# A change to a kernel

A Trainium2 kernel in Tile for eight cores. Each change is traced through the code before it is run; then its result is given, and at the end why.

## The inputs

From the reference program:

~~~python
kernel_name = 'mk_macaron_d1_jaxref_r8_72aaf0'
_drawn_inputs = setup_float32
def setup_float32(seed: int=0):
    np.random.seed(seed)
    _w = jnp.asarray
    def _L0_attn_setup():
        import jax, jax.numpy as jnp
        import numpy as np
        N_HEADS = 16
        ROPE_BASE = 10000.0
        def _rope(x):
            B, L, H, Dh = x.shape
            half = Dh // 2
            inv_freq = 1.0 / ROPE_BASE ** (jnp.arange(0, half, dtype=jnp.float32) / half)
            ang = jnp.arange(L, dtype=jnp.float32)[:, None] * inv_freq[None, :]
            cos = jnp.concatenate([jnp.cos(ang), jnp.cos(ang)], axis=-1).astype(x.dtype)
            sin = jnp.concatenate([jnp.sin(ang), jnp.sin(ang)], axis=-1).astype(x.dtype)
            cos = cos[None, :, None, :]
            sin = sin[None, :, None, :]
            x1, x2 = (x[..., :half], x[..., half:])
            rot = jnp.concatenate([-x2, x1], axis=-1)
            return x * cos + rot * sin
        key = jax.random.key(0)
        k1, k2, k3 = jax.random.split(key, 3)
        B, L, D = (2, 256, 128)
        x = jax.random.normal(k1, (B, L, D), dtype=jnp.float32)
        w_qkv = jax.random.normal(k2, (3 * D, D), dtype=jnp.float32) * D ** (-0.5)
        w_out = jax.random.normal(k3, (D, D), dtype=jnp.float32) * D ** (-0.5)
        return {'x': x, 'w_qkv': w_qkv, 'w_out': w_out}
    _L0_attn_in = _L0_attn_setup()
    def _L0_ffn_setup():
        import jax, jax.numpy as jnp
        import numpy as np
        B, S, D, E, F = (2, 256, 128, 14, 256)
        key = jax.random.key(0)
        k = jax.random.split(key, 4)
        h = jax.random.normal(k[0], (B, S, D), dtype=jnp.float32)
        router_w = jax.random.normal(k[1], (D, E), dtype=jnp.float32) * 0.02
        w1 = jax.random.uniform(k[2], (E, D, F), dtype=jnp.float32, minval=-1.0, maxval=1.0) * float(np.sqrt(6.0 / D))
        w2 = jax.random.uniform(k[3], (E, F, D), dtype=jnp.float32, minval=-1.0, maxval=1.0) * float(np.sqrt(6.0 / F))
        b1 = jnp.zeros((E, F), dtype=jnp.float32)
        b2 = jnp.zeros((E, D), dtype=jnp.float32)
        return {'h': h, 'router_w': router_w, 'w1': w1, 'b1': b1, 'w2': w2, 'b2': b2}
    _L0_ffn_in = _L0_ffn_setup()
    _d = {'L0_attn_x': _L0_attn_in['x'], 'L0_attn_w_qkv': _L0_attn_in['w_qkv'], 'L0_attn_w_out': _L0_attn_in['w_out'], 'L0_ffn_router_w': _L0_ffn_in['router_w'], 'L0_ffn_w1': _L0_ffn_in['w1'], 'L0_ffn_b1': _L0_ffn_in['b1'], 'L0_ffn_w2': _L0_ffn_in['w2'], 'L0_ffn_b2': _L0_ffn_in['b2']}
    _x0 = _d['L0_attn_x']
    _d['L0_attn_x'] = jax.random.normal(jax.random.fold_in(jax.random.key(0), 1), (4, 1024, 128), dtype=_x0.dtype)
    del _x0
    return _d
def setup_float32(seed=0):
    import zlib
    import numpy as np
    out = dict(_drawn_inputs(seed))
    spreads = {'L0_ffn_b1': (0.0, 0.711), 'L0_ffn_b2': (0.0, 0.684)}
    factors = {}
    for name, (base, spread) in spreads.items():
        noise = np.random.default_rng([zlib.crc32(name.encode()), seed]).standard_normal(out[name].shape)
        drawn = base * np.exp(spread * noise) if base else spread * noise
        out[name] = jnp.asarray(drawn.astype(out[name].dtype))
    for name, factor in factors.items():
        out[name] = (out[name] * factor).astype(out[name].dtype)
    return out
def setup_inputs():
    return {k: jnp.asarray(v).astype(jnp.bfloat16) for k, v in setup_float32(0).items()}
~~~

## The kernel

This version passes the check below.

~~~python
from functools import partial
import numpy as np
import ml_dtypes
import concourse.tile as tile
from concourse import mybir
import concourse.bass as bass
from concourse.libnrt import (
    PhysicalAddress,
    get_dma_mask_from_physical,
    logical_to_physical_core_id,
)
BF = mybir.dt.bfloat16
F32 = mybir.dt.float32
U32 = mybir.dt.uint32
AF = mybir.ActivationFunctionType
OP = mybir.AluOpType
ENG = mybir.EngineType
NE = 14
SCALE = 8.0 ** -0.5
def input_shard_spec():
    return {"L0_attn_x": (("core_a", "core_b"), "hbm", None)}
def _tables():
    p = np.arange(128)
    d = p % 8
    inv = 1.0 / 10000.0 ** (np.arange(4, dtype=np.float32) / 4.0)
    ang = np.arange(1024, dtype=np.float32)[:, None] * inv[None, :].astype(np.float32)
    perm = (4 * np.arange(128)[None, :] + np.arange(4)[:, None]).reshape(-1)
    perm = np.concatenate([perm, 512 + perm])
    c, s = np.cos(ang)[perm], np.sin(ang)[perm]
    cos = c[:, d % 4].T
    sin = s[:, d % 4].T
    tab = np.zeros((2, 128, 1024), np.float32)
    for h in range(2):
        tab[h, :, :512] = cos[:, h * 512 : h * 512 + 512]
        tab[h, :, 512:] = sin[:, h * 512 : h * 512 + 512]
    cf = np.zeros((128, 160), np.float32)
    cf[:, :14] = np.arange(14)[None, :]
    for j in range(4):
        cf[:, 14 + j] = ((p % 32) // 8 == j).astype(np.float32)
    cf[:, 18:22] = -0.5
    cf[:, 22] = np.e
    cf[:, 32:160] = np.eye(128)
    cb = np.eye(128).astype(np.float32)
    sel = np.zeros((NE, NE, 128), np.float32)
    for e in range(NE):
        sel[e, e, :] = 1.0
    bf = ml_dtypes.bfloat16
    blob = np.concatenate([cf.view(bf), cb.astype(bf)], axis=1)
    return tab.astype(bf), blob, sel.astype(bf)
def kernel(tc, ins, outs):
    nc = tc.nc
    x_in, out = ins["L0_attn_x"], outs[0]
    tab_np, cb_np, sel_np = _tables()
    tab_d = nc.inline_tensor(tab_np, name="rope_tab")
    cb_d = nc.inline_tensor(cb_np, name="const_bf16")
    sel_d = nc.inline_tensor(sel_np, name="const_sel")
    pid = nc.sync.partition_id()
    with (
        tc.sbuf_pool(name="const", bufs=1) as cp,
        tc.sbuf_pool(name="work", bufs=2) as wp,
        tc.sbuf_pool(name="probs", bufs=6) as prp,
        tc.psum_pool(name="ps", bufs=1) as pp,
    ):
        x0 = cp.tile([128, 4, 128], BF, name="x0")
        nc.sync.dma_start(out=x0[:], in_=x_in[0].rearrange("(p t) d -> p t d", t=4))
        cblob = cp.tile([128, 448], BF, name="cblob")
        nc.scalar.dma_start(out=cblob[:], in_=cb_d[:, :])
        w1 = cp.tile([128, NE, 256], BF, name="w1")
        nc.sync.dma_start(out=w1[:], in_=ins["L0_ffn_w1"][:, :, :].rearrange("e d f -> d e f"))
        rw = cp.tile([128, NE], BF, name="rw")
        nc.scalar.dma_start(out=rw[:], in_=ins["L0_ffn_router_w"][:, :])
        sel = cp.tile([NE, NE, 128], BF, name="sel")
        nc.scalar.dma_start(out=sel[:], in_=sel_d[:, :, :])
        bias = cp.tile([NE, 384], BF, name="bias")
        wq = cp.tile([128, 4, 128], BF, name="wq")
        nc.scalar.dma_start(
            out=wq[:, :3], in_=ins["L0_attn_w_qkv"][:, :].rearrange("(c p) d -> p c d", p=128)
        )
        nc.scalar.dma_start(out=wq[:, 3], in_=ins["L0_attn_w_out"][:, :])
        w2 = cp.tile([128, NE, 2, 128], BF, name="w2")
        nc.sync.dma_start(
            out=w2[:], in_=ins["L0_ffn_w2"][:, :, :].rearrange("e (p c) d -> p e c d", c=2)
        )
        tab = cp.tile([128, 1024], BF, name="tab")
        nc.sync.dma_start(
            out=tab[:], in_=tab_d[bass.ds(pid % 2, 1), :, :].rearrange("o p f -> p (o f)")
        )
        cf = cblob[:, :320].bitcast(F32)
        ident = cblob[:, 320:448]
        identf = cf[:, 32:160]
        iota = cf[:, :NE]
        neghalf = cf[:, 18:22]
        w1v = w1[:].rearrange("d e (f c) -> d e c f", c=2)
        b1v = bias[:, :256].rearrange("e (f c) -> e c f", c=2)
        b2v = bias[:, 256:]
        warm = cp.tile([128, 512], BF, name="warm")
        nc.vector.memset(warm[:], 0.0)
        def keep_warm(k, tag="acc"):
            pz = pp.tile([128, 512], F32, tag=tag, name="pz")
            for _ in range(k):
                nc.tensor.matmul(pz[:], warm[:, :128], warm[:], start=True, stop=True)
        vaug = cp.tile([128, 8, 4, 4, 32], BF, name="vaug")
        vflat = vaug[:].rearrange("p k i (w jj) c -> p k (i w) jj c", jj=2)
        nc.gpsimd.memset(vaug[:, :4], 0.0)
        nc.vector.memset(vaug[:, 4:], 0.0)
        nc.gpsimd.dma_start(out=bias[:, :256], in_=ins["L0_ffn_b1"][:, :])
        nc.gpsimd.dma_start(out=bias[:, 256:], in_=ins["L0_ffn_b2"][:, :])
        wT = cp.tile([128, 6, 128], BF, name="wT")
        def prep_weights():
            pw = pp.tile([128, 4, 128], BF, tag="o", name="pw")
            for c in range(4):
                nc.tensor.transpose(pw[:, c], wq[:, c], ident)
            nc.scalar.copy(wT[:, :4], pw[:])
            for c in range(2):
                src = wT[:, c].rearrange("p (h t u) -> p h t u", t=2, u=4)
                dst = wT[:, 4 + c].rearrange("p (h t u) -> p h t u", t=2, u=4)
                nc.gpsimd.tensor_scalar(dst[:, :, 0], src[:, :, 1], -1.0, 1.0, op0=OP.mult, op1=OP.mult)
                nc.gpsimd.tensor_copy(dst[:, :, 1], src[:, :, 0])
        relaxed = [False]
        busy = set()
        def layernorm(xs, T):
            st = wp.tile([128, T, 6], F32, tag=f"st{T}", name="st")
            mv = wp.tile([128, T, 2], F32, tag=f"mv{T}", name="mv")
            for t in range(T):
                nc.vector.bn_stats(st[:, t], xs[:, t])
            for t in range(T):
                nc.vector.bn_aggr(mv[:, t], st[:, t])
            ve = wp.tile([128, T], F32, tag=f"ve{T}", name="ve")
            nc.vector.tensor_scalar(ve[:], mv[:, :, 1], 1e-5, None, op0=OP.add)
            rs = wp.tile([128, T], F32, tag=f"rs{T}", name="rs")
            nc.gpsimd.tensor_tensor(rs[:], ve[:], neghalf[:, :T], op=OP.pow)
            yield
            if relaxed[0]:
                yield
            h = wp.tile([128, T, 128], BF, tag=f"h{T}", name="h")
            for t in range(T):
                nc.vector.tensor_scalar(
                    h[:, t], xs[:, t], mv[:, t, 0:1], rs[:, t : t + 1], op0=OP.subtract, op1=OP.mult
                )
            return h
        def transposed(h, T, key):
            ps = pp.tile([128, T, 128], BF, tag="m", name="psT")
            for t in range(T):
                nc.tensor.transpose(ps[:, t], h[:, t], ident)
            hT = wp.tile([128, T * 128], BF, tag=f"hT{key}", name="hT")
            nc.vector.tensor_copy(hT[:], ps[:].rearrange("p t n -> p (t n)"))
            return hT
        def front(xs, T, use_act):
            n = T * 128
            h = yield from layernorm(xs, T)
            yield
            hT = transposed(h, T, f"f{T}")
            yield
            lg = pp.tile([128, T, 16], F32, tag="m", name="lg")
            for t in range(T):
                nc.tensor.matmul(lg[:, t, :NE], hT[:, t * 128 : t * 128 + 128], rw[:], start=True, stop=True)
            ls = wp.tile([128, T, NE], F32, tag=f"ls{T}", name="ls")
            nc.vector.tensor_copy(ls[:], lg[:, :, :NE])
            mx = wp.tile([128, T, 8], F32, tag=f"mx{T}", name="mx")
            ix = wp.tile([128, T, 8], U32, tag=f"ix{T}", name="ix")
            oh = wp.tile([128, T, NE], BF, tag=f"oh{T}", name="oh")
            for t in range(T):
                nc.vector.max(mx[:, t], ls[:, t])
            for t in range(T):
                nc.vector.max_index(ix[:, t], mx[:, t], ls[:, t])
            ixf = wp.tile([128, T], F32, tag=f"ixf{T}", name="ixf")
            nc.vector.tensor_copy(ixf[:], ix[:, :, 0])
            for t in range(T):
                nc.vector.tensor_scalar(oh[:, t], iota, ixf[:, t : t + 1], None, op0=OP.is_equal)
            yield
            if relaxed[0]:
                yield
            po = pp.tile([NE, n], BF, tag="m", name="po")
            for t in range(T):
                nc.tensor.transpose(po[:, t * 128 : t * 128 + 128], oh[:, t], ident)
            ohT = wp.tile([NE, n], BF, tag=f"ohT{T}", name="ohT")
            nc.vector.tensor_copy(ohT[:], po[:])
            yield
            sh = wp.tile([128, T, NE], F32, tag=f"sh{T}", name="sh")
            nc.gpsimd.tensor_tensor(
                sh[:], ls[:], mx[:, :, 0:1].to_broadcast([128, T, NE]), op=OP.subtract
            )
            ex = wp.tile([128, T, NE], F32, tag=f"ex{T}", name="ex")
            if use_act:
                nc.scalar.activation(ex[:], sh[:], AF.Exp)
            else:
                nc.gpsimd.tensor_tensor(
                    ex[:], cf[:, 22:23].unsqueeze(1).to_broadcast([128, T, NE]), sh[:], op=OP.pow
                )
            return hT[:], ohT[:], ex
        def gate(ex, T):
            sm = wp.tile([128, T], F32, tag=f"sm{T}", name="sm")
            nc.vector.reduce_sum(sm[:], ex[:], axis=mybir.AxisListType.X)
            gw = wp.tile([128, T], F32, tag=f"gw{T}", name="gw")
            nc.vector.reciprocal(gw[:], sm[:])
            nc.vector.tensor_scalar(gw[:], gw[:], 0.5, None, op0=OP.mult)
            return gw
        def masks_by_dma(ohT, T):
            n = T * 128
            M = wp.tile([128, NE, n], BF, tag=f"M{T}", name="M")
            dr = tc.dram_tile([NE, n], BF)
            nc.sync.dma_start(out=dr[:, :], in_=ohT)
            nc.sync.dma_start(
                out=M[:].rearrange("p e n -> p (e n)"),
                in_=dr.rearrange("e n -> (e n)").unsqueeze(0).to_broadcast([128, NE * n]),
            )
            return M
        def moe_up(T, hT, ohT, M, hid_tag, per, lead=2):
            n = T * 128
            xm = wp.tile([128, NE, n], BF, tag=f"xm{T}", name="xm")
            hid = pp.tile([128, 2, n], F32, tag=hid_tag, name="hid")
            busy.add(hid_tag)
            by_pe = M is None
            if by_pe:
                M = wp.tile([128, NE, n], BF, tag=f"M{T}", name="M")
            chunks = [range(e0, min(e0 + per, NE)) for e0 in range(0, NE, per)]
            def prepare(es):
                ee = slice(es[0], es[-1] + 1)
                if by_pe:
                    pm = pp.tile([128, per, n], F32, tag="S", name="pm", bufs=2)
                    for e in es:
                        nc.tensor.matmul(pm[:, e - es[0]], sel[:, e], ohT, start=True, stop=True)
                    nc.scalar.copy(M[:, ee], pm[:, : len(es)])
                nc.vector.tensor_tensor(
                    xm[:, ee], M[:, ee], hT.unsqueeze(1).to_broadcast([128, len(es), n]), op=OP.mult
                )
            def up(es):
                for e in es:
                    for c in range(2):
                        nc.tensor.matmul(
                            hid[:, c], w1v[:, e, c], xm[:, e], start=(e == 0 and c == 0), stop=False,
                            skip_group_check=True,
                        )
            fill = by_pe and T == 2
            for k in range(min(lead, len(chunks))):
                prepare(chunks[k])
                if fill:
                    keep_warm(2 + 2 * k)
                    yield
            yield
            for k in range(len(chunks)):
                if k + lead < len(chunks):
                    prepare(chunks[k + lead])
                up(chunks[k])
                yield 1
            for c in range(2):
                nc.tensor.matmul(hid[:, c], b1v[:, c], ohT, start=False, stop=(c == 1), skip_group_check=True)
            return hid, M
        def moe_gelu(hid, T):
            g = wp.tile([128, 2, T * 128], BF, tag=f"g{T}", name="g")
            nc.scalar.activation(g[:], hid[:], AF.Gelu)
            busy.discard("hid")
            return g
        def moe_down(xs, T, res, ohT, ex, M, g, on_act):
            n = T * 128
            gm = wp.tile([128, NE, 2, n], BF, tag=f"gm{T}", name="gm")
            po2 = pp.tile([128, n], F32, tag="o", name="po2")
            busy.add("o")
            step = 2 if T == 2 else 4
            chunks = [range(e0, min(e0 + step, NE)) for e0 in range(0, NE, step)]
            def masked(es):
                ee, ne = slice(es[0], es[-1] + 1), len(es)
                nc.vector.tensor_tensor(
                    gm[:, ee],
                    M[:, ee].unsqueeze(2).to_broadcast([128, ne, 2, n]),
                    g[:].unsqueeze(1).to_broadcast([128, ne, 2, n]),
                    op=OP.mult,
                )
            masked(chunks[0])
            yield
            for k, es in enumerate(chunks):
                if k + 1 < len(chunks):
                    masked(chunks[k + 1])
                for e in es:
                    for c in range(2):
                        first = e == 0 and c == 0
                        if T == 1:
                            nc.tensor.matmul(po2[:], gm[:, e, c], w2[:, e, c], start=first, stop=False)
                        else:
                            nc.tensor.matmul(po2[:], w2[:, e, c], gm[:, e, c], start=first, stop=False)
                if k + 1 < len(chunks):
                    yield 1
            gw = gate(ex, T)
            if T == 1:
                nc.tensor.matmul(po2[:], ohT, b2v, start=False, stop=True)
                nc.vector.scalar_tensor_tensor(
                    res[:, 0], po2[:], gw[:, 0:1], xs[:, 0], op0=OP.mult, op1=OP.add
                )
                busy.discard("o")
                return
            nc.tensor.matmul(po2[:], b2v, ohT, start=False, stop=True)
            yield 1
            oT = wp.tile([128, n], BF, tag=f"oT{T}", name="oT")
            if on_act:
                nc.scalar.copy(oT[:], po2[:])
            else:
                nc.vector.tensor_copy(oT[:], po2[:])
            busy.discard("o")
            yield
            pb = pp.tile([128, T, 128], BF, tag="m", name="pb")
            for t in range(T):
                nc.tensor.transpose(pb[:, t], oT[:, t * 128 : t * 128 + 128], ident)
            for t in range(T):
                nc.vector.scalar_tensor_tensor(
                    res[:, t], pb[:, t], gw[:, t : t + 1], xs[:, t], op0=OP.mult, op1=OP.add
                )
        def run(g):
            while True:
                try:
                    next(g)
                except StopIteration as s:
                    return s.value
        x1 = cp.tile([128, 4, 128], F32, name="x1")
        qm = cp.tile([128, 4, 512], BF, name="qm")
        kvo = [cp.tile([128, 512], BF, name=f"kvo{g}") for g in range(2)]
        kvr = [cp.tile([128, 512], BF, name=f"kvr{g}") for g in range(2)]
        def qkv(g):
            ts = slice(2 * g, 2 * g + 2)
            h2 = yield from layernorm(x1[:, ts], 2)
            yield
            hT = transposed(h2, 2, "a")
            yield
            pq = pp.tile([128, 2, 256], F32, tag="S", name="pq", bufs=2)
            pr = pp.tile([128, 2, 256], F32, tag="S", name="pr", bufs=2)
            for rot, t in ((4, pr), (0, pq)):
                for c in range(2):
                    nc.tensor.matmul(t[:, c], wT[:, (1 - c) + rot], hT[:], start=True, stop=True)
            pv = pp.tile([128, 2, 128], F32, tag="m", name="pv")
            for t in range(2):
                nc.tensor.matmul(pv[:, t], hT[:, t * 128 : t * 128 + 128], wT[:, 2], start=True, stop=True)
            rot = pr
            if g == 0:
                rot = wp.tile([128, 2, 256], BF, tag="rot", name="rot", bufs=1)
                nc.scalar.copy(rot[:], pr[:])
            nc.scalar.copy(kvo[g][:, 256:], pv[:].rearrange("p t d -> p (t d)"))
            yield
            s = slice(g * 256, g * 256 + 256)
            cos, sin = tab[:, s], tab[:, 512 + g * 256 : 768 + g * 256]
            a = wp.tile([128, 2, 256], BF, tag="ra", name="ra")
            b = wp.tile([128, 2, 256], BF, tag="rb", name="rb")
            nc.vector.tensor_tensor(a[:], pq[:], cos.unsqueeze(1).to_broadcast([128, 2, 256]), op=OP.mult)
            nc.vector.tensor_tensor(b[:], rot[:], sin.unsqueeze(1).to_broadcast([128, 2, 256]), op=OP.mult)
            nc.vector.tensor_tensor(kvo[g][:, :256], a[:, 0], b[:, 0], op=OP.add)
            q = wp.tile([128, 256], BF, tag="q", name="q")
            nc.vector.tensor_tensor(q[:], a[:, 1], b[:, 1], op=OP.add)
            for j in range(4):
                nc.vector.tensor_scalar(qm[:, j, s], q[:], cf[:, 14 + j : 15 + j], None, op0=OP.mult)
        def expand_v(src, slot):
            v = src[:, 256:].rearrange("p (t iw jj d) -> p t iw jj d", t=2, iw=8, jj=2)
            for jj in range(2):
                nc.gpsimd.tensor_copy(
                    vflat[:, 2 * slot : 2 * slot + 2, :, jj, 16 * jj : 16 * jj + 8], v[:, :, :, jj]
                )
        def phys(logical):
            return PhysicalAddress.from_phys(logical_to_physical_core_id(logical))
        def hop(arm, rank):
            base = arm.logical - arm.logical % 8
            dst = phys(base + rank)
            return dst, get_dma_mask_from_physical(arm.pa.phys, dst.phys)
        def exchange(g):
            with tc.collective(
                replica_groups=[list(range(8))], shared_outs=[kvr[g][:]], sems=1, stream=f"x{g}"
            ) as cc:
                (rs,) = cc.sems
                for arm in tc.SwitchCoreId([ENG.Pool], n=128):
                    dst, mask = hop(arm, arm.logical % 8 ^ 1)
                    cc.remote_dma(
                        kvr[g][:], kvo[g][:], remote_sem=rs, pid=dst.pnc, routing_id=dst.rid,
                        dma_engine_mask=mask,
                    )
                    cc.wait_inc(rs, mask.bit_count(), acquire=[kvr[g][:]])
        def both(main, side):
            side = list(side)
            for _ in main:
                for g in list(side):
                    try:
                        next(g)
                    except StopIteration:
                        side.remove(g)
            return side
        def alternate(*gens):
            both(gens[0], gens[1:])
            for g in gens[1:]:
                run(g)
        class Result:
            def __init__(self, g):
                self.g, self.v = g, None
            def __iter__(self):
                self.v = yield from self.g
        def dummy(func):
            d = wp.tile([128, 1], F32, tag="dummy", name="dummy")
            nc.scalar.activation(d[:], cf[:, 22:23], func)
        order = tc.manual_schedule(engines={ENG.PE, ENG.Activation, ENG.DVE})
        order.__enter__()
        ts = [slice(0, 2), slice(2, 4)]
        dummy(AF.Gelu)
        keep_warm(9)
        fr = [Result(front(x0[:, ts[g]], 2, False)) for g in range(2)]
        f0, f1 = (iter(f) for f in fr)
        next(f0)
        next(f1)
        for jj in range(2):
            nc.vector.memset(vflat[:, :, :, jj, 16 * jj + 8 : 16 * jj + 9], 1.0)
        next(f0)
        next(f0)
        keep_warm(3)
        next(f1)
        next(f0)
        keep_warm(1)
        next(f1)
        keep_warm(2)
        next(f0)
        run(f0)
        hT0, ohT0, ex0 = fr[0].v
        w0 = Result(moe_up(2, hT0, ohT0, None, "hid", 4))
        i0 = iter(w0)
        next(i0)
        next(f1)
        next(i0)
        next(i0)
        next(i0)
        next(f1)
        run(f1)
        hT1, ohT1, ex1 = fr[1].v
        M1 = masks_by_dma(ohT1, 2)
        run(i0)
        hid0, M0 = w0.v
        g0 = moe_gelu(hid0, 2)
        prep_weights()
        d0 = moe_down(x0[:, ts[0]], 2, x1[:, ts[0]], ohT0, ex0, M0, g0, True)
        for _ in range(9):
            next(d0)
        u1 = Result(moe_up(2, hT1, ohT1, M1, "acc", 2))
        i1 = iter(u1)
        def second():
            hid1, _ = u1.v
            g1 = moe_gelu(hid1, 2)
            dummy(AF.Exp)
            yield
            yield from moe_down(x0[:, ts[1]], 2, x1[:, ts[1]], ohT1, ex1, M1, g1, False)
            yield from send(1)
        def send(g):
            yield from qkv(g)
            expand_v(kvo[g], 2 * g)
            exchange(g)
            expand_v(kvr[g], 2 * g + 1)
        sec = second()
        first = send(0)
        next(i1)
        next(i1)
        run(d0)
        next(first)
        next(i1)
        next(i1)
        next(first)
        next(first)
        next(i1)
        next(first)
        run(i1)
        next(sec)
        keep_warm(6, "o")
        run(first)
        x2 = cp.tile([128, 4, 128], F32, name="x2")
        xo = cp.tile([128, 4, 128], BF, name="xo")
        kts = []
        for g in range(2):
            for src in (kvo[g], kvr[g]):
                kts += [src[:, :128], src[:, 128:256]]
        side = []
        load = [0]
        def attention(blocks):
            pend = None
            for t0, T, done in blocks:
                QB = T * 128
                nk = 512 // QB
                qs = slice(t0 * 128, t0 * 128 + QB)
                acc = None
                for k0 in range(0, 8, nk):
                    for j in range(4):
                        pts = []
                        for ih in range(2):
                            sp = pp.tile([128, 2, nk, QB], F32, tag="S", name="sp", bufs=2)
                            for kk in range(nk):
                                for i2 in range(2):
                                    i = ih * 2 + i2
                                    r = slice(32 * i, 32 * i + 32)
                                    nc.tensor.matmul(
                                        sp[:, i2, kk], kts[k0 + kk][r], qm[r, j, qs], start=True, stop=True
                                    )
                            pt = prp.tile([128, 2, nk, QB], BF, tag="pt", name="pt")
                            nc.scalar.activation(pt[:], sp[:], AF.Exp, scale=SCALE)
                            pts.append(pt)
                            if ih == 0:
                                yield
                        if pend:
                            pend()
                        if acc is None:
                            acc = pp.tile([128, 2, QB], F32, tag="acc", name="acc")
                        pend = partial(weigh, acc, pts, k0, j, nk, t0, T, done)
                        yield
            pend()
        def weigh(acc, pts, k0, j, nk, t0, T, done):
            last = k0 + nk == 8 and j == 3
            for kk in range(nk):
                for i in range(4):
                    r = slice(32 * i, 32 * i + 32)
                    nc.tensor.matmul(
                        acc[r, j // 2], vaug[:, k0 + kk, i, j], pts[i // 2][:, i % 2, kk],
                        start=(k0 == 0 and kk == 0 and j == 0), stop=last and kk == nk - 1,
                        skip_group_check=True,
                    )
            if last:
                of = wp.tile([128, 2, T * 128], F32, tag=f"of{T}", name="of")
                nc.vector.tensor_copy(of[:], acc[:])
                side.append(chain(normalise(of, t0, T), done))
        def normalise(of, t0, T):
            yield
            pt_ = pp.tile([128, T, 2, 128], F32, tag="m", name="ptT")
            for t in range(T):
                for w in range(2):
                    nc.tensor.transpose(pt_[:, t, w], of[:, w, t * 128 : t * 128 + 128], identf)
            rc = wp.tile([128, T, 2, 8], F32, tag=f"rc{T}", name="rc")
            nc.vector.reciprocal(rc[:], pt_[:].rearrange("p t w (h c) -> p t w h c", c=16)[:, :, :, :, 8])
            ot = wp.tile([128, T, 128], BF, tag=f"ot{T}", name="ot")
            for t in range(T):
                pt5 = pt_[:, t].rearrange("p w (i jj c) -> p w i jj c", i=4, jj=2)
                o5 = ot[:, t].rearrange("p (i w jj d) -> p i w jj d", i=4, w=2, jj=2)
                rc5 = rc[:, t].rearrange("p w (i jj) -> p w i jj", jj=2)
                for w in range(2):
                    nc.vector.tensor_tensor(
                        o5[:, :, w], pt5[:, w, :, :, :8],
                        rc5[:, w].unsqueeze(3).to_broadcast([128, 4, 2, 8]), op=OP.mult,
                    )
            yield
            pa = pp.tile([128, T, 128], BF, tag="m", name="pa")
            for t in range(T):
                nc.tensor.transpose(pa[:, t], ot[:, t], ident)
            at = wp.tile([128, T, 128], BF, tag=f"at{T}", name="at")
            nc.vector.tensor_copy(at[:], pa[:])
            yield
            pj = pp.tile([128, T, 128], F32, tag="m", name="pj")
            for t in range(T):
                nc.tensor.matmul(pj[:, t], at[:, t], wT[:, 3], start=True, stop=True)
            nc.vector.tensor_tensor(x2[:, t0 : t0 + T], pj[:], x1[:, t0 : t0 + T], op=OP.add)
        def ffn2_up(t0, T):
            hT, ohT, ex = yield from front(x2[:, t0 : t0 + T], T, True)
            M = masks_by_dma(ohT, T)
            for _ in range(5):
                yield
            hid, _ = yield from moe_up(T, hT, ohT, M, "hid", 2 * (3 - T))
            yield
            return hid, M, ohT, ex
        def ffn2_down(t0, T, hid, M, ohT, ex):
            g = moe_gelu(hid, T)
            yield
            s = slice(t0, t0 + T)
            yield from moe_down(x2[:, s], T, xo[:, s], ohT, ex, M, g, False)
        def early():
            hid, M, ohT, ex = yield from ffn2_up(0, 2)
            yield from ffn2_down(0, 2, hid, M, ohT, ex)
            yield
            gather(0)
        def last():
            hT, ohT, ex = yield from front(x2[:, 3:4], 1, False)
            hid, M = yield from moe_up(1, hT, ohT, None, "acc", 8)
            g = moe_gelu(hid, 1)
            yield
            yield from moe_down(x2[:, 3:4], 1, xo[:, 3:4], ohT, ex, M, g, False)
        def down_mid():
            yield from ffn2_down(2, 1, *mid.v)
        def chain(*gens):
            for g in gens:
                yield from g
        allx = [cp.tile([128, 7, 256], BF, name=f"allx{p}") for p in range(2)]
        outv = out[:, :, :].rearrange("b (h p t) d -> p (b h) (t d)", h=2, t=4)
        def gather(p):
            xof = xo[:, 2 * p : 2 * p + 2].rearrange("p t d -> p (t d)")
            cols = slice(256 * p, 256 * p + 256)
            with tc.collective(
                replica_groups=[list(range(8))], shared_outs=[allx[p][:]], sems=1, stream=f"gather{p}"
            ) as cc:
                (rs,) = cc.sems
                for arm in tc.SwitchCoreId([ENG.Pool], n=128):
                    rank = arm.logical % 8
                    if rank != 0:
                        dst, mask = hop(arm, 0)
                        cc.remote_dma(
                            allx[p][:, rank - 1], xof, remote_sem=rs, pid=dst.pnc, routing_id=dst.rid,
                            dma_engine_mask=mask,
                        )
                    else:
                        cc.wait_entry_barrier(synchronizes=[])
                        base = arm.logical
                        tot = 0
                        for r in range(1, 8):
                            tot += get_dma_mask_from_physical(phys(base + r).phys, arm.pa.phys).bit_count()
                        cc.wait_inc(rs, tot, acquire=[allx[p][:]])
            if p == 0:
                nc.gpsimd.dma_start(out=outv[:, 0, cols], in_=xof)
                nc.gpsimd.dma_start(out=outv[:, 1:8, cols], in_=allx[p][:])
            else:
                nc.sync.dma_start(out=outv[:, 0, cols], in_=xof)
                nc.sync.dma_start(out=outv[:, 1:5, cols], in_=allx[p][:, :4])
                nc.scalar.dma_start(out=outv[:, 5:8, cols], in_=allx[p][:, 4:])
        relaxed[0] = True
        def blank():
            for p in range(2):
                nc.vector.memset(allx[p][:], 0.0)
                yield
        mid = Result(ffn2_up(2, 1))
        side.append(chain(sec, blank()))
        for _ in attention([(0, 2, early()), (2, 1, iter(mid)), (3, 1, last())]):
            load[0] = 0
            for g in list(side):
                if load[0] < 1:
                    try:
                        load[0] += next(g) or 0
                    except StopIteration:
                        side.remove(g)
            free = {"o", "hid"} - busy
            if load[0] < 1 and free:
                keep_warm(1, min(free))
        relaxed[0] = False
        end = side.pop()
        alternate(end, chain(*side, down_mid()))
        order.__exit__(None, None, None)
        gather(1)
~~~

## The check

Each version is built for the chip and then run in the instruction-level simulator with its race detector on. The run must end, and the outputs must be finite and agree with the reference within bounds. A version can fail by a data race, a semaphore race, a deadlock, NaN or inf, wrong values, a read of memory that it has not written, or a refusal by the build. The simulator fills memory that was never written with NaN and refuses most reads of bytes that still belong to an earlier tile. Tile gives a tile its slot at its first write; tiles of one tag take their slots in the order in which the code first writes them, while other ready work may be reordered; a deadlock over slots is found when the kernel is built.

## Change 1, to the kernel above

~~~diff
--- before.py
+++ after.py
@@ -195,24 +195,19 @@
             nc.vector.reciprocal(gw[:], sm[:])
             nc.vector.tensor_scalar(gw[:], gw[:], 0.5, None, op0=OP.mult)
             return gw
-        def masks_by_dma(ohT, T):
+        def masks_by_dma(M, ohT, T):
             n = T * 128
-            M = wp.tile([128, NE, n], BF, tag=f"M{T}", name="M")
             dr = tc.dram_tile([NE, n], BF)
             nc.sync.dma_start(out=dr[:, :], in_=ohT)
-            nc.sync.dma_start(
-                out=M[:].rearrange("p e n -> p (e n)"),
-                in_=dr.rearrange("e n -> (e n)").unsqueeze(0).to_broadcast([128, NE * n]),
-            )
-            return M
-        def moe_up(T, hT, ohT, M, hid_tag, per, lead=2):
+            nc.sync.dma_start(out=M, in_=dr.unsqueeze(0).to_broadcast([128, NE, n]))
+        def hidden(T, tag):
+            busy.add(tag)
+            return pp.tile([128, 2, T * 128], F32, tag=tag, name="hid")
+        def masks(T):
+            return wp.tile([128, NE, T * 128], BF, tag=f"M{T}", name="M")
+        def moe_up(T, hT, ohT, M, hid, per, lead=2, by_pe=False):
             n = T * 128
             xm = wp.tile([128, NE, n], BF, tag=f"xm{T}", name="xm")
-            hid = pp.tile([128, 2, n], F32, tag=hid_tag, name="hid")
-            busy.add(hid_tag)
-            by_pe = M is None
-            if by_pe:
-                M = wp.tile([128, NE, n], BF, tag=f"M{T}", name="M")
             chunks = [range(e0, min(e0 + per, NE)) for e0 in range(0, NE, per)]
             def prepare(es):
                 ee = slice(es[0], es[-1] + 1)
@@ -237,22 +232,30 @@
                 if fill:
                     keep_warm(2 + 2 * k)
                     yield
-            yield
             for k in range(len(chunks)):
+                yield 1
                 if k + lead < len(chunks):
                     prepare(chunks[k + lead])
                 up(chunks[k])
-                yield 1
+            yield
             for c in range(2):
                 nc.tensor.matmul(hid[:, c], b1v[:, c], ohT, start=False, stop=(c == 1), skip_group_check=True)
-            return hid, M
         def moe_gelu(hid, T):
             g = wp.tile([128, 2, T * 128], BF, tag=f"g{T}", name="g")
             nc.scalar.activation(g[:], hid[:], AF.Gelu)
             busy.discard("hid")
             return g
-        def moe_down(xs, T, res, ohT, ex, M, g, on_act):
+        def moe_down(xs, T, res, ohTs, exs, M, g, on_act):
             n = T * 128
+            per = T // len(ohTs)
+            def bias2():
+                for u, ohT in enumerate(ohTs):
+                    s = slice(u * per * 128, (u + 1) * per * 128)
+                    a = (ohT, b2v) if T == 1 else (b2v, ohT)
+                    nc.tensor.matmul(po2[:, s], *a, start=False, stop=True, skip_group_check=True)
+            def gates():
+                gs = [gate(ex, per) for ex in exs]
+                return [gs[t // per][:, t % per : t % per + 1] for t in range(T)]
             gm = wp.tile([128, NE, 2, n], BF, tag=f"gm{T}", name="gm")
             po2 = pp.tile([128, n], F32, tag="o", name="po2")
             busy.add("o")
@@ -267,29 +270,26 @@
                     op=OP.mult,
                 )
             masked(chunks[0])
-            yield
             for k, es in enumerate(chunks):
+                yield 1
                 if k + 1 < len(chunks):
                     masked(chunks[k + 1])
                 for e in es:
                     for c in range(2):
                         first = e == 0 and c == 0
                         if T == 1:
-                            nc.tensor.matmul(po2[:], gm[:, e, c], w2[:, e, c], start=first, stop=False)
+                            nc.tensor.matmul(po2[:], gm[:, e, c], w2[:, e, c], start=first, stop=False, skip_group_check=True)
                         else:
-                            nc.tensor.matmul(po2[:], w2[:, e, c], gm[:, e, c], start=first, stop=False)
-                if k + 1 < len(chunks):
-                    yield 1
-            gw = gate(ex, T)
+                            nc.tensor.matmul(po2[:], w2[:, e, c], gm[:, e, c], start=first, stop=False, skip_group_check=True)
+            gw = gates()
+            bias2()
             if T == 1:
-                nc.tensor.matmul(po2[:], ohT, b2v, start=False, stop=True)
                 nc.vector.scalar_tensor_tensor(
-                    res[:, 0], po2[:], gw[:, 0:1], xs[:, 0], op0=OP.mult, op1=OP.add
+                    res[:, 0], po2[:], gw[0], xs[:, 0], op0=OP.mult, op1=OP.add
                 )
                 busy.discard("o")
                 return
-            nc.tensor.matmul(po2[:], b2v, ohT, start=False, stop=True)
-            yield 1
+            yield
             oT = wp.tile([128, n], BF, tag=f"oT{T}", name="oT")
             if on_act:
                 nc.scalar.copy(oT[:], po2[:])
@@ -302,7 +302,7 @@
                 nc.tensor.transpose(pb[:, t], oT[:, t * 128 : t * 128 + 128], ident)
             for t in range(T):
                 nc.vector.scalar_tensor_tensor(
-                    res[:, t], pb[:, t], gw[:, t : t + 1], xs[:, t], op0=OP.mult, op1=OP.add
+                    res[:, t], pb[:, t], gw[t], xs[:, t], op0=OP.mult, op1=OP.add
                 )
         def run(g):
             while True:
@@ -412,8 +412,9 @@
         next(f0)
         run(f0)
         hT0, ohT0, ex0 = fr[0].v
-        w0 = Result(moe_up(2, hT0, ohT0, None, "hid", 4))
-        i0 = iter(w0)
+        M0, M1 = masks(2), masks(2)
+        hid0 = hidden(2, "hid")
+        i0 = moe_up(2, hT0, ohT0, M0[:], hid0, 4, by_pe=True)
         next(i0)
         next(f1)
         next(i0)
@@ -422,22 +423,20 @@
         next(f1)
         run(f1)
         hT1, ohT1, ex1 = fr[1].v
-        M1 = masks_by_dma(ohT1, 2)
+        masks_by_dma(M1[:], ohT1, 2)
         run(i0)
-        hid0, M0 = w0.v
         g0 = moe_gelu(hid0, 2)
         prep_weights()
-        d0 = moe_down(x0[:, ts[0]], 2, x1[:, ts[0]], ohT0, ex0, M0, g0, True)
+        d0 = moe_down(x0[:, ts[0]], 2, x1[:, ts[0]], [ohT0], [ex0], M0, g0, True)
         for _ in range(9):
             next(d0)
-        u1 = Result(moe_up(2, hT1, ohT1, M1, "acc", 2))
-        i1 = iter(u1)
+        hid1 = hidden(2, "acc")
+        i1 = moe_up(2, hT1, ohT1, M1[:], hid1, 2)
         def second():
-            hid1, _ = u1.v
             g1 = moe_gelu(hid1, 2)
             dummy(AF.Exp)
             yield
-            yield from moe_down(x0[:, ts[1]], 2, x1[:, ts[1]], ohT1, ex1, M1, g1, False)
+            yield from moe_down(x0[:, ts[1]], 2, x1[:, ts[1]], [ohT1], [ex1], M1, g1, False)
             yield from send(1)
         def send(g):
             yield from qkv(g)
@@ -467,15 +466,14 @@
             for src in (kvo[g], kvr[g]):
                 kts += [src[:, :128], src[:, 128:256]]
         side = []
-        load = [0]
-        def attention(blocks):
+        def attention():
             pend = None
-            for t0, T, done in blocks:
+            accs = {}
+            for t0, T, keys, key_acc, off, done in phases:
                 QB = T * 128
                 nk = 512 // QB
                 qs = slice(t0 * 128, t0 * 128 + QB)
-                acc = None
-                for k0 in range(0, 8, nk):
+                for k0 in range(keys[0], keys[1], nk):
                     for j in range(4):
                         pts = []
                         for ih in range(2):
@@ -494,24 +492,26 @@
                                 yield
                         if pend:
                             pend()
-                        if acc is None:
-                            acc = pp.tile([128, 2, QB], F32, tag="acc", name="acc")
-                        pend = partial(weigh, acc, pts, k0, j, nk, t0, T, done)
+                        fresh = key_acc not in accs
+                        if fresh:
+                            accs[key_acc] = pp.tile([128, 2, QB], F32, tag="acc", name="acc")
+                        a = accs[key_acc][:, :, off : off + QB]
+                        end = done if k0 + nk == keys[1] and j == 3 else None
+                        pend = partial(weigh, a, pts, k0, j, nk, fresh, t0, T, end)
                         yield
             pend()
-        def weigh(acc, pts, k0, j, nk, t0, T, done):
-            last = k0 + nk == 8 and j == 3
+        def weigh(acc, pts, k0, j, nk, fresh, t0, T, done):
             for kk in range(nk):
                 for i in range(4):
                     r = slice(32 * i, 32 * i + 32)
                     nc.tensor.matmul(
                         acc[r, j // 2], vaug[:, k0 + kk, i, j], pts[i // 2][:, i % 2, kk],
-                        start=(k0 == 0 and kk == 0 and j == 0), stop=last and kk == nk - 1,
+                        start=fresh and kk == 0, stop=done is not None and kk == nk - 1,
                         skip_group_check=True,
                     )
-            if last:
+            if done is not None:
                 of = wp.tile([128, 2, T * 128], F32, tag=f"of{T}", name="of")
-                nc.vector.tensor_copy(of[:], acc[:])
+                nc.vector.tensor_copy(of[:], acc)
                 side.append(chain(normalise(of, t0, T), done))
         def normalise(of, t0, T):
             yield
@@ -542,32 +542,55 @@
             for t in range(T):
                 nc.tensor.matmul(pj[:, t], at[:, t], wT[:, 3], start=True, stop=True)
             nc.vector.tensor_tensor(x2[:, t0 : t0 + T], pj[:], x1[:, t0 : t0 + T], op=OP.add)
-        def ffn2_up(t0, T):
-            hT, ohT, ex = yield from front(x2[:, t0 : t0 + T], T, True)
-            M = masks_by_dma(ohT, T)
+        class Early:
+            M = hid = None
+            left = 2
+            ohTs, exs = [None, None], [None, None]
+            def tile(self, t):
+                hT, ohT, ex = yield from front(x2[:, t : t + 1], 1, True)
+                self.ohTs[t], self.exs[t] = ohT, ex
+                if self.M is None:
+                    self.M, self.hid = masks(2), hidden(2, "hid")
+                s = slice(t * 128, t * 128 + 128)
+                masks_by_dma(self.M[:, :, s], ohT, 1)
+                for _ in range(5):
+                    yield
+                yield from moe_up(1, hT, ohT, self.M[:, :, s], self.hid[:, :, s], 4)
+                self.left -= 1
+                if t == 0:
+                    return
+                yield
+                while self.left:
+                    yield
+                g = moe_gelu(self.hid, 2)
+                yield
+                yield from moe_down(x2[:, 0:2], 2, xo[:, 0:2], self.ohTs, self.exs, self.M, g, False)
+                yield
+                gather(0)
+        early = Early()
+        third = {}
+        def third_up():
+            hT, ohT, ex = yield from front(x2[:, 2:3], 1, True)
+            M = masks(1)
+            masks_by_dma(M[:], ohT, 1)
             for _ in range(5):
                 yield
-            hid, _ = yield from moe_up(T, hT, ohT, M, "hid", 2 * (3 - T))
-            yield
-            return hid, M, ohT, ex
-        def ffn2_down(t0, T, hid, M, ohT, ex):
-            g = moe_gelu(hid, T)
-            yield
-            s = slice(t0, t0 + T)
-            yield from moe_down(x2[:, s], T, xo[:, s], ohT, ex, M, g, False)
-        def early():
-            hid, M, ohT, ex = yield from ffn2_up(0, 2)
-            yield from ffn2_down(0, 2, hid, M, ohT, ex)
-            yield
-            gather(0)
+            hid = hidden(1, "hid")
+            yield from moe_up(1, hT, ohT, M[:], hid, 4)
+            third.update(hid=hid, M=M, ohT=ohT, ex=ex)
+        def third_down():
+            g = moe_gelu(third["hid"], 1)
+            yield
+            yield from moe_down(
+                x2[:, 2:3], 1, xo[:, 2:3], [third["ohT"]], [third["ex"]], third["M"], g, False
+            )
         def last():
             hT, ohT, ex = yield from front(x2[:, 3:4], 1, False)
-            hid, M = yield from moe_up(1, hT, ohT, None, "acc", 8)
+            M, hid = masks(1), hidden(1, "acc")
+            yield from moe_up(1, hT, ohT, M[:], hid, 8, by_pe=True)
             g = moe_gelu(hid, 1)
             yield
-            yield from moe_down(x2[:, 3:4], 1, xo[:, 3:4], ohT, ex, M, g, False)
-        def down_mid():
-            yield from ffn2_down(2, 1, *mid.v)
+            yield from moe_down(x2[:, 3:4], 1, xo[:, 3:4], [ohT], [ex], M, g, False)
         def chain(*gens):
             for g in gens:
                 yield from g
@@ -607,21 +630,30 @@
             for p in range(2):
                 nc.vector.memset(allx[p][:], 0.0)
                 yield
-        mid = Result(ffn2_up(2, 1))
+        phases = [
+            (0, 2, (0, 4), "a", 0, None),
+            (0, 1, (4, 8), "a", 0, early.tile(0)),
+            (1, 1, (4, 8), "a", 128, early.tile(1)),
+            (2, 1, (0, 8), "b", 0, third_up()),
+            (3, 1, (0, 8), "c", 0, last()),
+        ]
         side.append(chain(sec, blank()))
-        for _ in attention([(0, 2, early()), (2, 1, iter(mid)), (3, 1, last())]):
-            load[0] = 0
+        weight = {}
+        for _ in attention():
+            total = 0
             for g in list(side):
-                if load[0] < 1:
+                w = weight.get(id(g), 0)
+                if total + w <= 1:
+                    total += w
                     try:
-                        load[0] += next(g) or 0
+                        weight[id(g)] = next(g) or 0
                     except StopIteration:
                         side.remove(g)
             free = {"o", "hid"} - busy
-            if load[0] < 1 and free:
+            if total < 1 and free:
                 keep_warm(1, min(free))
         relaxed[0] = False
         end = side.pop()
-        alternate(end, chain(*side, down_mid()))
+        alternate(end, chain(*side, third_down()))
         order.__exit__(None, None, None)
         gather(1)
~~~

### Trace

1. The diff, hunk by hunk.
   - `masks_by_dma` takes `M` and writes a slice from a `[14, n]` DRAM tile. `hidden(T, tag)` makes the PSUM tile and marks `busy`. `masks(T)` makes a tile of tag `M{T}`.
   - `moe_up` takes `hid` and `by_pe`, and its yields move so that `yield 1` precedes each `up`.
   - `moe_down` takes the lists `ohTs` and `exs`. `bias2` and `gates` read every entry of them, and the yields move.
   - The prologue calls `masks(2), masks(2)`, `hidden(2, "hid")` and `hidden(2, "acc")`.
   - `attention` walks five `phases`. `accs` is shared by key "a", `weigh` takes `fresh`, and the slice offset is `off`.
   - `Early` replaces one T=2 front by two T=1 fronts feeding one `hid`, one `M` and one `moe_down`. `third_up` and `third_down` replace `mid`.
   - The driver loop gates each generator by the weight it last yielded.

2. Masks and prologue. `M2` has two slots. M0 and M1 fill them, and `self.M` takes M0's slot, whose readers end in `run(d0)`, before attention. The DMA output `M[:, :, s]` is `[128, 14, 128]`, and the broadcast source has that shape. `M[:]` and `hid0` are made before `i0` writes them. PSUM stays at o 1, m 1, S 4, acc 1 and hid 1, which is eight banks.

3. Attention accumulator. Phase 0 has QB=256, nk=2 and k0 = 0, 2. Phases 1 and 2 have QB=128, nk=4 and k0 = 4. `accs["a"]` is `[128, 2, 256]` F32, one bank. Do the later slices lose their bits? For `accs["a"]`, `start=fresh and kk == 0` is true only for the first j of phase 0, once per quadrant. The Trainium skill's PSUM page says `first_mm` clears the bank on the written quadrants only, so all later matmuls add, or overwrite on first touch of `acc[r, 1]`. The copy of columns 0:128 precedes phase 2's writes in the trace, and `accs["b"]` is made after `pend()` for phase 2. Sound.

4. Counting attention yields (bodies): phase 0 takes 1–16, phase 1 17–24, phase 2 25–32, phase 3 33–48 and phase 4 49–64. `weigh` is deferred by one j, so the ending weigh of a phase runs between the first and second yield of the next. Tile(0)'s chain is therefore first stepped in body 26, tile(1)'s in body 34 and third's in body 50. `last()` is appended after body 64, and `side.pop()` takes it.

5. `sec` is stepped from body 1: masked(0) in 1, chunks 0–6 in 2–8, `oT` in 9, `pb` and layernorm in 10, then 11, 12, 13, 14. Rope, `exchange(1)` and `expand_v` run in 15. Keys 4–7 are first read just before yield 17, after body 15, so `kvo[1]` and `kvr[1]` are written earlier in the trace. Blank ends in 17.

6. Tile(0), one step per body.
   - 26 to 28 normalise, and 29 does `x2` and the start of layernorm.
   - 30 is the relaxed yield, 31 `h`, 32 `transposed`, 33 the router, 34 relaxed, 35 `po` and `ohT`.
   - 36 does `ex`, `hidden` and `masks_by_dma`; 36–40 hold the five yields.
   - 41 prepares, 42–45 run the four ups, and 46 does the bias and `left = 1`.

7. Tile(1) is 8 later: `ohT` in 43, masks in 44, prepare in 49, ups in 50–53, bias in 54. Could its `start` at e=0, c=0 clear bits that tile(0) still needs in the same `hid` bank? Tile(0)'s last matmul is in body 46 and the clearing one in body 50. The clear leaves data alone, so tile(0)'s sums stand. That closes.

8. After body 54 tile(1) continues: `moe_gelu` in 55, `masked(chunks[0])` in 56, then chunks k=0..6 in 57–63. Body 63 also runs `gates()` and `bias2()`, and `oT` is in 64. So `self.ohTs[0]` and `self.exs[0]` are last read in body 63.

9. Third's chain is tile(0)'s plus 24: `ohT` in 59, `ex` in 60, its five yields in 60–64, and `hidden(1, "hid")` after the loop. Early's Gelu at 55 precedes that use of `hid`, so the `hid` tag is in order. Does third get those bodies? Its steps have weight 0, and `total + w <= 1` admits weight 0 after tile(1)'s weight 1. So it does advance in 57–63.

10. How many slots have the T=1 tags now? `ohT = wp.tile([NE, n], BF, tag=f"ohT{T}", ...)` lives in `wp`, with `bufs=2`. Four fronts now run with T=1: tile(0), tile(1), third, last. Formerly there were two. The first two `ohT1` tiles fill both slots in bodies 35 and 43. The third is first written by `nc.vector.tensor_copy(ohT[:], po[:])` in body 59. It needs tile(0)'s slot, whose release depends on all accessors, including `bias2` in body 63.

11. Could the release come early enough anyway? `bias2` issues on PE after the chunk-6 matmuls, which read `gm` chunk 6. That chunk comes from `masked(chunks[6])` in body 62 on DVE. The order is fixed by `tc.manual_schedule(engines={ENG.PE, ENG.Activation, ENG.DVE})`, so DVE reaches body 62 only after the body-59 copy. The cycle is: third's `ohT` copy waits for tile(0)'s `ohT` slot; that waits for `bias2`; that waits for `gm` chunks 4 to 6; those stand behind the copy on DVE. The margin is about four bodies, so a miscount of one or two does not break it.

12. `ex1` has the same fault. Third's `nc.scalar.activation(ex[:], ...)` in body 60 needs `exs[0]`'s slot, read by `gate` in body 63. Other T=1 tags (`hTf1`, `ls1`, `mx1`, `xm1`, `h1`) are last read before the third front: tile(0)'s `hT` in 43, for example. `M1` is used only by third and last, and has two slots.

13. Weighing. The PSUM sharing in `hid` and `acc` holds, and the key order holds. The `ohT1` cycle does not depend on timing, since it follows from the written order on PE and DVE with two slots. It would be met while slots are allotted during the build, before any value exists. The forecast is a deadlock over the `ohT1` slots, with `ex1` as a second instance.

Verdict before the run: it deadlocks (chance of passing: 5 in 100).

### Result

The version deadlocked.

~~~text
concourse.bass_interp.DeadlockException: Deadlock detected!
Tile ohT_2399 (needed by I-2400, InstTensorCopy from kernel.py::177) is waiting for a slot of tag 'ohT1' of pool 'work' (bufs=2); all of that tag's slots are held by ohT_1716, ohT_1957.
Tile ex_2435 (needed by I-2436, InstActivation from kernel.py::185) is waiting for a slot of tag 'ex1' of pool 'work' (bufs=2); all of that tag's slots are held by ex_1757, ex_1996.
If the tiles on a line above must be live at the same time, raise bufs= for their tag or give some of them another tag.
Core 0, ins I-2428, InstTensorTensor from kernel.py::266 deadlocked waiting for instruction I-2400, InstTensorCopy from kernel.py::177 to start in instruction I-2428
Core 0, ins I-2439, InstDMACopy from kernel.py::201 deadlocked waiting for instruction I-2400, InstTensorCopy from kernel.py::177 to complete in instruction I-2439
Core 0, ins I-2440, InstDMACopy from kernel.py::202 deadlocked waiting for instruction I-2439, InstDMACopy from kernel.py::201 to complete in instruction I-2440
Core 0, ins I-2451, InstActivation from kernel.py::489 deadlocked waiting for instruction I-2436, InstActivation from kernel.py::185 to start in instruction I-2451
Core 0, ins I-2452, InstTensorTensor from kernel.py::266 deadlocked waiting for instruction I-2428, InstTensorTensor from kernel.py::266 to start in instruction I-2452
Core 0, ins I-2453, InstMatmult from kernel.py::283 deadlocked waiting for instruction I-2428, InstTensorTensor from kernel.py::266 to complete in instruction I-2453
Core 0, ins I-2454, InstMatmult from kernel.py::283 deadlocked waiting for instruction I-2428, InstTensorTensor from kernel.py::266 to complete in instruction I-2454
Core 0, ins I-2454, InstMatmult from kernel.py::283 deadlocked waiting for instruction I-2453, InstMatmult from kernel.py::283 to start in instruction I-2454
Core 0, ins I-2455, InstMatmult from kernel.py::283 deadlocked waiting 
~~~

## Trying a fix

Steps 10 to 12 found it: `ohT_2399` (I-2400) and `ex_2435` (I-2436) wait while `ohT_1716`, `ohT_1957`, `ex_1757` and `ex_1996` hold both slots. The merged `moe_down` needs both early pairs, so third's pair requires a third slot in each tag.

~~~diff
--- before.py
+++ after.py
@@ -174,5 +174,5 @@
             for t in range(T):
                 nc.tensor.transpose(po[:, t * 128 : t * 128 + 128], oh[:, t], ident)
-            ohT = wp.tile([NE, n], BF, tag=f"ohT{T}", name="ohT")
+            ohT = wp.tile([NE, n], BF, tag=f"ohT{T}", name="ohT", bufs=4 - T)
             nc.vector.tensor_copy(ohT[:], po[:])
             yield
@@ -181,5 +181,5 @@
                 sh[:], ls[:], mx[:, :, 0:1].to_broadcast([128, T, NE]), op=OP.subtract
             )
-            ex = wp.tile([128, T, NE], F32, tag=f"ex{T}", name="ex")
+            ex = wp.tile([128, T, NE], F32, tag=f"ex{T}", name="ex", bufs=4 - T)
             if use_act:
                 nc.scalar.activation(ex[:], sh[:], AF.Exp)
~~~

Tags `ohT1` and `ex1` get three slots, and the T=2 tags keep two. Third can write before the early readers finish. The fronts are at most three live at once: `last()` starts after body 64, when tile(0)'s pair was last read in body 63. The added SBUF is under 1 KiB per partition. The remaining risk is a later slot cycle, for instance over `gw1`, but early's pair there is read in the first steps of the tail, before other gates. Chance of passing: 89 in 100.

The patched version passed the check.

The patched version passed, so the `ohT1` cycle is cured with the change kept whole, for a little more SBUF; it was not run on a chip. The run tested both `bufs=4 - T` lines together. "requires a third slot in each tag" is proven for neither line alone, and is false for `ex1` by the code: its wait closes no cycle. Filling slices of one joint `ohT` tile, as `M` is filled, would by the code be another way; it was not run.

## Why change 1 failed

From the code and the message: with two slots, both held, a tag's third tile waits for a release, and neither that release nor anything it waits for may stand behind the wait in a manually ordered engine. Before the change the T=1 tags had two front tiles, for `mid` and `last`, so two slots never made a first write wait.

The message shows the DVE link of the `ohT1` cycle: I-2428, a product of `masked`, waits for I-2400, the `ohT` copy, to start.

On a chip. The build stops while the instructions are being ordered, so no program exists and nothing reaches a chip.

The trace in hindsight. The forecast was right, with the real cause. Steps 8 to 11 decided it; recounted, bodies 35, 43, 59 and 63 and `gm` chunks 4 to 6 hold, as do the 64 attention yields.

Step 12 is false in "`ex1` has the same fault": the slot wait exists, but no cycle of its own. `gate` in body 63 runs on DVE behind chunks 4 to 6 of `masked`, none of which needs ACT work after body 60. Step 13 repeats it as "a second instance".

Step 2 is false in where it ends M0's readers: the last one, `masked(chunks[6])`, runs in the seventh of the nine `next(d0)` calls, before `run(d0)`. Nothing else rests on it. Step 11's margin is nearer three bodies than four, since a copy in body 62 would follow `masked(chunks[6])`. The deadlock settles the slot question, not steps 3 or 7; the patched version, whose PSUM code is the same, agrees with them.

To carry over. When a change splits one tile-producing stage into several that share a tag and are consumed together later, count the tiles alive at once against `bufs`, and check whether the freeing read, or anything it waits for on any engine, stands behind the next tile's first write in a manually ordered engine.
